# Order of the PSUM evacuations on the Scalar engine in the software-pipelined first cross-attention phase

A Trainium2 kernel in raw Bass, reviewed for correctness before it was run.

## The reference

~~~python
import numpy as np
import jax
import jax.numpy as jnp
def _softmax(x, axis=-1):
    return jax.nn.softmax(x, axis=axis)
def _gelu(x):
    return jax.nn.gelu(x, approximate=True)
def _silu(x):
    return jax.nn.silu(x)
def _sigmoid(x):
    return jax.nn.sigmoid(x)
def _layernorm(x, axis=-1, eps=1e-05):
    m = jnp.mean(x, axis=axis, keepdims=True)
    v = jnp.var(x, axis=axis, keepdims=True)
    return (x - m) / jnp.sqrt(v + eps)
def _scatter_add(tgt, idx, src, axis=0):
    return tgt.at[idx].add(src)
def _segment_sum(src, seg, n):
    return jax.ops.segment_sum(src, seg, n)
kernel_name = 'mk_xattn_ffn_d2_seqx_r8_39718b'
def setup_inputs(seed: int=0):
    np.random.seed(seed)
    _w = jnp.asarray
    def _rec_inputs():
        import jax
        import jax.numpy as jnp
        _rk = jax.random.key(seed)
        x = 7.22e-05 + 1 * jax.random.normal(jax.random.fold_in(_rk, 1), (64, 128, 128), jnp.float32)
        _lenS = 128 - jax.random.randint(jax.random.fold_in(_rk, 7), (64,), 0, max(1, 128 // 4) + 1, jnp.int32)
        _lenS2 = 77 - jax.random.randint(jax.random.fold_in(_rk, 8), (64,), 0, max(1, 77 // 4) + 1, jnp.int32)
        _ctx_1024P = jax.random.normal(jax.random.fold_in(_rk, 11), (64, 16, 128), jnp.float32)
        _ctx_1024c = jax.random.dirichlet(jax.random.fold_in(_rk, 511), 0.3 * jnp.ones((16,), jnp.float32), (64, 77))
        _ctx_1024t = jnp.einsum('bsk,bkd->bsd', _ctx_1024c, _ctx_1024P)
        _ctx_1024t = _ctx_1024t * jax.lax.rsqrt(jnp.mean(jnp.square(_ctx_1024t)) + 1e-12) * 0.953939
        ctx_1024 = 4.13588e-05 + 0.999923 * (_ctx_1024t + 0.3 * jax.random.normal(jax.random.fold_in(_rk, 611), (64, 77, 128), jnp.float32))
        return (x, ctx_1024)
    x, ctx_1024 = _rec_inputs()
    def _L0_xattn_setup():
        import jax, jax.numpy as jnp
        import numpy as np
        H = 16
        D_K = 128
        D_V = 128
        D_MODEL = 128
        B = 4
        S = 256
        def _split_heads(x):
            b, s, d = x.shape
            return x.reshape(b, s, H, d // H).transpose(0, 2, 1, 3)
        key = jax.random.key(seed)
        ks = jax.random.split(key, 11)
        sc_in = 1.0 / np.sqrt(D_MODEL).astype(np.float32)
        sc_k = 1.0 / np.sqrt(D_K).astype(np.float32)
        return {'queries': jax.random.normal(ks[0], (B, S, D_MODEL), jnp.float32), 'keys': jax.random.normal(ks[1], (B, S, D_MODEL), jnp.float32), 'values': jax.random.normal(ks[2], (B, S, D_MODEL), jnp.float32), 'Wq': jax.random.normal(ks[3], (D_MODEL, D_K), jnp.float32) * sc_in, 'bq': jnp.zeros((D_K,), jnp.float32), 'Wk': jax.random.normal(ks[4], (D_MODEL, D_K), jnp.float32) * sc_in, 'bk': jnp.zeros((D_K,), jnp.float32), 'Wv': jax.random.normal(ks[5], (D_MODEL, D_V), jnp.float32) * sc_in, 'bv': jnp.zeros((D_V,), jnp.float32), 'Wo': jax.random.normal(ks[6], (D_K, D_MODEL), jnp.float32) * sc_k, 'bo': jnp.zeros((D_MODEL,), jnp.float32)}
    _L0_xattn_all = _L0_xattn_setup()
    _L0_xattn_in = {k: v for k, v in _L0_xattn_all.items() if k in ('Wq', 'bq', 'Wk', 'bk', 'Wv', 'bv', 'Wo', 'bo')}
    del _L0_xattn_all
    def _L0_ffn_setup():
        import jax, jax.numpy as jnp
        import numpy as np
        EMB = 128
        FF = 4 * EMB
        def _ternary(w):
            scale = jnp.maximum(jnp.mean(jnp.abs(w)), 1e-08)
            w_t = jnp.clip(jnp.round(w / scale), -1.0, 1.0)
            return w + jax.lax.stop_gradient(w_t - w)
        key = jax.random.key(seed)
        kx, k1, k2, kb1, kb2 = jax.random.split(key, 5)
        x = jax.random.normal(kx, (4, 256, EMB), dtype=jnp.float32)
        lim1 = 1.0 / np.sqrt(EMB)
        lim2 = 1.0 / np.sqrt(FF)
        W1 = jax.random.uniform(k1, (FF, EMB), jnp.float32, -lim1, lim1)
        b1 = jax.random.uniform(kb1, (FF,), jnp.float32, -lim1, lim1)
        W2 = jax.random.uniform(k2, (EMB, FF), jnp.float32, -lim2, lim2)
        b2 = jax.random.uniform(kb2, (EMB,), jnp.float32, -lim2, lim2)
        return {'x': x, 'W1': W1, 'b1': b1, 'W2': W2, 'b2': b2}
    _L0_ffn_all = _L0_ffn_setup()
    _L0_ffn_in = {k: v for k, v in _L0_ffn_all.items() if k in ('W1', 'b1', 'W2', 'b2')}
    del _L0_ffn_all
    def _L1_xattn_setup():
        import jax, jax.numpy as jnp
        import numpy as np
        IN_CH = 128
        ATT_DIM = 128
        B, L1, L2 = (8, 256, 256)
        key = jax.random.key(seed)
        ks = jax.random.split(key, 8)
        s = 1.0 / np.sqrt(IN_CH)
        return {'input_1': jax.random.normal(ks[0], (B, L1, IN_CH), dtype=jnp.float32), 'input_2': jax.random.normal(ks[1], (B, L2, IN_CH), dtype=jnp.float32), 'Wq': jax.random.uniform(ks[2], (IN_CH, ATT_DIM), jnp.float32, -s, s), 'bq': jnp.zeros((ATT_DIM,), jnp.float32), 'Wk': jax.random.uniform(ks[3], (IN_CH, ATT_DIM), jnp.float32, -s, s), 'bk': jnp.zeros((ATT_DIM,), jnp.float32), 'Wv': jax.random.uniform(ks[4], (IN_CH, ATT_DIM), jnp.float32, -s, s), 'bv': jnp.zeros((ATT_DIM,), jnp.float32)}
    _L1_xattn_all = _L1_xattn_setup()
    _L1_xattn_in = {k: v for k, v in _L1_xattn_all.items() if k in ('Wq', 'bq', 'Wk', 'bk', 'Wv', 'bv')}
    del _L1_xattn_all
    def _L1_ffn_setup():
        import jax, jax.numpy as jnp
        import numpy as np
        TOP_K = 2
        key = jax.random.key(seed)
        ks = jax.random.split(key, 6)
        B, S, D, U, E = (4, 128, 128, 512, 8)
        return {'x': jax.random.normal(ks[0], (B, S, D), dtype=jnp.float32), 'w_up': jax.random.normal(ks[1], (E, U, D), dtype=jnp.float32), 'w_down': jax.random.normal(ks[2], (E, D, U), dtype=jnp.float32), 'b_up': jax.random.normal(ks[3], (E, U), dtype=jnp.float32), 'b_down': jax.random.normal(ks[4], (E, D), dtype=jnp.float32), 'w_router': jax.random.normal(ks[5], (E, D), dtype=jnp.float32)}
    _L1_ffn_all = _L1_ffn_setup()
    _L1_ffn_in = {k: v for k, v in _L1_ffn_all.items() if k in ('w_up', 'w_down', 'b_up', 'b_down', 'w_router')}
    del _L1_ffn_all
    return {'x': x, 'ctx_1024': ctx_1024, 'L0_xattn_Wq': _L0_xattn_in['Wq'], 'L0_xattn_bq': _L0_xattn_in['bq'], 'L0_xattn_Wk': _L0_xattn_in['Wk'], 'L0_xattn_bk': _L0_xattn_in['bk'], 'L0_xattn_Wv': _L0_xattn_in['Wv'], 'L0_xattn_bv': _L0_xattn_in['bv'], 'L0_xattn_Wo': _L0_xattn_in['Wo'], 'L0_xattn_bo': _L0_xattn_in['bo'], 'L0_ffn_W1': _L0_ffn_in['W1'], 'L0_ffn_b1': _L0_ffn_in['b1'], 'L0_ffn_W2': _L0_ffn_in['W2'], 'L0_ffn_b2': _L0_ffn_in['b2'], 'L1_xattn_Wq': _L1_xattn_in['Wq'], 'L1_xattn_bq': _L1_xattn_in['bq'], 'L1_xattn_Wk': _L1_xattn_in['Wk'], 'L1_xattn_bk': _L1_xattn_in['bk'], 'L1_xattn_Wv': _L1_xattn_in['Wv'], 'L1_xattn_bv': _L1_xattn_in['bv'], 'L1_ffn_w_up': _L1_ffn_in['w_up'], 'L1_ffn_w_down': _L1_ffn_in['w_down'], 'L1_ffn_b_up': _L1_ffn_in['b_up'], 'L1_ffn_b_down': _L1_ffn_in['b_down'], 'L1_ffn_w_router': _L1_ffn_in['w_router']}
def reference(x, ctx_1024, L0_xattn_Wq, L0_xattn_bq, L0_xattn_Wk, L0_xattn_bk, L0_xattn_Wv, L0_xattn_bv, L0_xattn_Wo, L0_xattn_bo, L0_ffn_W1, L0_ffn_b1, L0_ffn_W2, L0_ffn_b2, L1_xattn_Wq, L1_xattn_bq, L1_xattn_Wk, L1_xattn_bk, L1_xattn_Wv, L1_xattn_bv, L1_ffn_w_up, L1_ffn_w_down, L1_ffn_b_up, L1_ffn_b_down, L1_ffn_w_router):
    import jax
    import jax.numpy as jnp
    def _L0_xattn_ref(queries, keys, values, Wq, bq, Wk, bk, Wv, bv, Wo, bo):
        import jax, jax.numpy as jnp
        import numpy as np
        H = 16
        D_K = 128
        D_V = 128
        D_MODEL = 128
        B = 4
        S = 256
        def _split_heads(x):
            b, s, d = x.shape
            return x.reshape(b, s, H, d // H).transpose(0, 2, 1, 3)
        q = _split_heads(queries @ Wq + bq)
        k = _split_heads(keys @ Wk + bk)
        v = _split_heads(values @ Wv + bv)
        scores = jnp.einsum('bhqd,bhkd->bhqk', q, k) / jnp.sqrt(jnp.float32(D_K))
        weights = jax.nn.softmax(scores, axis=-1)
        o = jnp.einsum('bhqk,bhkd->bhqd', weights, v)
        b_, h_, s_, dh = o.shape
        o = o.transpose(0, 2, 1, 3).reshape(b_, s_, D_K)
        return o @ Wo + bo
    def _L0_ffn_ref(x, W1, b1, W2, b2):
        import jax, jax.numpy as jnp
        import numpy as np
        EMB = 128
        FF = 4 * EMB
        def _ternary(w):
            scale = jnp.maximum(jnp.mean(jnp.abs(w)), 1e-08)
            w_t = jnp.clip(jnp.round(w / scale), -1.0, 1.0)
            return w + jax.lax.stop_gradient(w_t - w)
        h = jnp.einsum('bsd,fd->bsf', x, _ternary(W1)) + b1
        h = jax.nn.gelu(h, approximate=False)
        out = jnp.einsum('bsf,df->bsd', h, _ternary(W2)) + b2
        return out
    def _L1_xattn_ref(input_1, input_2, Wq, bq, Wk, bk, Wv, bv):
        import jax, jax.numpy as jnp
        import numpy as np
        IN_CH = 128
        ATT_DIM = 128
        B, L1, L2 = (8, 256, 256)
        scale = 1.0 / np.sqrt(ATT_DIM).astype(np.float32)
        Q = jnp.einsum('bld,de->ble', input_1, Wq) + bq
        K = jnp.einsum('bld,de->ble', input_2, Wk) + bk
        V = jnp.einsum('bld,de->ble', input_2, Wv) + bv
        scores = jnp.einsum('bqd,bkd->bqk', Q, K) * scale
        scores = jnp.clip(scores, -100.0, 100.0)
        weights = jax.nn.softmax(scores, axis=-1)
        return jnp.einsum('bqk,bkd->bqd', weights, V)
    def _L1_ffn_ref(x, w_up, w_down, b_up, b_down, w_router):
        import jax, jax.numpy as jnp
        import numpy as np
        TOP_K = 2
        logits = jnp.einsum('bsd,ed->bse', x, w_router)
        top_vals, top_idx = jax.lax.top_k(logits, TOP_K)
        router_weights = jax.nn.softmax(top_vals, axis=-1)
        up = jnp.einsum('eud,bsd->bseu', w_up, x) + b_up
        h = jax.nn.gelu(up, approximate=False)
        down = jnp.einsum('edu,bseu->bsed', w_down, h) + b_down
        sel = jnp.take_along_axis(down, top_idx[..., None], axis=2)
        return jnp.einsum('bskd,bsk->bsd', sel, router_weights)
    x = x + _L0_xattn_ref(_layernorm(x, axis=-1), ctx_1024, ctx_1024, L0_xattn_Wq, L0_xattn_bq, L0_xattn_Wk, L0_xattn_bk, L0_xattn_Wv, L0_xattn_bv, L0_xattn_Wo, L0_xattn_bo)
    x = x + _L0_ffn_ref(_layernorm(x, axis=-1), L0_ffn_W1, L0_ffn_b1, L0_ffn_W2, L0_ffn_b2)
    x = x + _L1_xattn_ref(_layernorm(x, axis=-1), ctx_1024, L1_xattn_Wq, L1_xattn_bq, L1_xattn_Wk, L1_xattn_bk, L1_xattn_Wv, L1_xattn_bv)
    x = x + _L1_ffn_ref(_layernorm(x, axis=-1), L1_ffn_w_up, L1_ffn_w_down, L1_ffn_b_up, L1_ffn_b_down, L1_ffn_w_router)
    return x
_drawn_inputs = setup_inputs
def setup_inputs(seed=0):
    import zlib
    import numpy as np
    out = dict(_drawn_inputs(seed))
    spreads = {'L0_xattn_bq': (0.0, 0.399),
     'L0_xattn_bk': (0.0, 2.0),
     'L0_xattn_bv': (0.0, 0.1),
     'L0_xattn_bo': (0.0, 0.1),
     'L1_xattn_bq': (0.0, 0.8),
     'L1_xattn_bk': (0.0, 2.0),
     'L1_xattn_bv': (0.0, 2.0)}
    factors = {'L0_ffn_b1': 4.394,
     'L0_ffn_b2': 64.0,
     'L1_xattn_Wq': 8.0,
     'L1_xattn_Wk': 8.0,
     'L1_xattn_Wv': 6.229,
     'L1_ffn_b_down': 8.0}
    for name, (base, spread) in spreads.items():
        noise = np.random.default_rng([zlib.crc32(name.encode()), seed]).standard_normal(out[name].shape)
        drawn = base * np.exp(spread * noise) if base else spread * noise
        out[name] = jnp.asarray(drawn.astype(out[name].dtype))
    for name, factor in factors.items():
        out[name] = (out[name] * factor).astype(out[name].dtype)
    return out
~~~

## The kernel before

This version deadlocked:

~~~text
DeadlockException: Deadlock detected!
simulate(): machine quiescent with 13 timeline(s) still parked — deadlock:
  core 0 I-1063: parked on SemWait { wait: SyncWait { sync_type: semaphore, id: 141, ant_name: Some("a_oT_done"), wait_mode: sem_ge_reg, wait_value: None, wait_reg: Some("Activation_tmp_1032") }, receive_overhead_ns: 4 }
  core 0 I-226: parked on SemWait { wait: SyncWait { sync_type: semaphore, id: 125, ant_name: Some("a_kparts_done"), wait_mode: sem_ge_reg, wait_value: None, wait_reg: Some("Pool_tmp_223") }, receive_overhead_ns: 35 }
  core 0 I-227: parked on DeviceAcquire { device: Engine { engine: Pool, component: WAIT_STAGE }, role: OTHER, parts: DeviceParts { mask: 65535, mode: 0 } }
  core 0 I-228: parked on DeviceAcquire { device: Engine { engine: Pool, component: WAIT_STAGE }, role: OTHER, parts: DeviceParts { mask: 65535, mode: 0 } }
  core 0 I-229: parked on DeviceAcquire { device: Engine { engine: Pool, component: WAIT_STAGE }, role: OTHER, parts: DeviceParts { mask: 65535, mode: 0 } }
  core 0 I-230: parked on DeviceAcquire { device: Engine { engine: Pool, component: WAIT_STAGE }, role: OTHER, parts: DeviceParts { mask: 65535, mode: 0 } }
  core 0 I-231: parked on DeviceAcquire { device: Engine { engine: Pool, component: WAIT_STAGE }, role: OTHER, parts: DeviceParts { mask: 65535, mode: 0 } }
  core 0 I-232: parked on DeviceAcquire { device: Engine { engine: Pool, component: WAIT_STAGE }, role: OTHER, parts: DeviceParts { mask: 65535, mode: 0 } }
[cut]
~~~

Parts that the change does not touch are left out, as marked.

~~~python
from contextlib import ExitStack
import numpy as np
import concourse.bass as bass
from concourse import mybir
F32 = mybir.dt.float32
F32R = mybir.dt.float32r
BF16 = mybir.dt.bfloat16
U32 = mybir.dt.uint32
I32 = mybir.dt.int32
ALU = mybir.AluOpType
ACT = mybir.ActivationFunctionType
AX_X = mybir.AxisListType.X
B, S, D = 64, 128, 128
KEYS = 77
HEADS, DH = 16, 8
FF = 512
E = 8
GB = 4
G = B // GB
HH = HEADS // 2
CH = 5
UNITS = 2 * GB
FLAT = CH * 128
SLOTS = 3
FC = FF // 128
EPS = 1e-5
ROW = D + 2
TT = 256
TB = TT // 128
TILES = (2 * B * S + E * (TT - 1)) // TT // 2 * 2 + 2
REGION = B * S + TT
SPARE = E * REGION
KMAX = B * S // TT
WCOLS = 2 * FF + FC + D
HIGH = 0xFFFFF000
SCALE = 1.0 / float(np.sqrt(np.float32(128.0)))
# ... lines 37 to 43 left out
PACK = {}
# ... lines 45 to 51 left out
PACK_COLS = _at
def build(nc, x, ctxT, pack, sel, identb, weights, before, tokens, padding, out, phases="ABCD"):
    with ExitStack() as stack:
        def sb(name, shape, dt=F32):
            return stack.enter_context(nc.sbuf_tensor(name, shape, dt))
        def sem(name):
            return stack.enter_context(nc.semaphore(name))
        X = sb("X", [128, B, D])
# ... lines 60 to 79 left out
        if "C" in phases:
            rows = nc.dram_tensor("rows", (SPARE + TT, ROW), F32, kind="Internal").ap()
# ... lines 82 to 106 left out
def attention0(nc, sem, x, ctxT, X, xg, P, selm, idb, halves, epsilons, passed, params_in):
    with ExitStack() as stack:
        def sb(name, shape, dt=F32):
            return stack.enter_context(nc.sbuf_tensor(name, shape, dt))
        def ps(name, shape, dt=F32):
            return stack.enter_context(nc.psum_tensor(name, shape, dt))
# ... lines 113 to 184 left out
        with nc.Block() as block:
# ... lines 186 to 213 left out
                    nc.gpsimd.tensor_tensor(veps[:], mv[:, :, 1], epsilons[:], ALU.add).then_inc(veps_done, 1)
                    pool.wait_ge(veps_done, g + 1)
                    nc.gpsimd.tensor_tensor(rstd[:], veps[:], halves[:], ALU.pow).then_inc(rstd_done, 1)
                    pool.wait_ge(xn_done, GB * g + GB)
                    nc.gpsimd.tensor_tensor(xg(g), xg(g), P("bo0").unsqueeze(1).to_broadcast([128, GB, D]),
                                            ALU.add).then_inc(bo_added, 1)
                def spread_keys(g, p):
                    if later(g, 2):
                        pool.wait_ge(s_done, UNITS * (g - 1))
                    for b in range(GB):
                        for a in range(2):
                            if b == 0:
                                pool.wait_ge(kparts_done, 2 * g + a + 1)
                            nc.gpsimd.tensor_tensor(
                                kbd[p][:, b, a, 0:HH * KEYS].rearrange("p (h k) -> p h k", h=HH),
                                kparts[:, a, b, :].unsqueeze(1).to_broadcast([128, HH, KEYS]),
                                P("kmask").unsqueeze(2).to_broadcast([128, HH, KEYS]), ALU.mult).then_inc(kbd_done, 1)
                norm(0)
                spread_keys(0, 0)
                def step(g, p):
                    norm(g + 1)
                    spread_keys(g + 1, 1 - p)
                over_groups(pool, lambda g: step(g, 0), step, lambda g: None)
            @block.vector
            def _(dve):
                for p in range(2):
                    dve.wait_ge(consts, 4)
                    for c in range(CH):
                        at = (DH + 1) * first_head(c)
                        ones = vx[p][:, c, :, at:at + SLOTS * (DH + 1)].rearrange("p n (s e) -> p n s e", e=DH + 1)
                        nc.vector.tensor_copy(ones[:, :, :, DH], P("vmask")[:, c * SLOTS:(c + 1) * SLOTS].unsqueeze(1)
                                              .to_broadcast([128, GB * 2, SLOTS])).then_inc(ones_set, 1)
                def stats_of(g, p, again):
                    hold(dve, x_in[p], 16 * (again + 1), passed)
                    for b in range(GB):
                        nc.vector.bn_stats(stats[:, b, :], xg(g, b)).then_inc(stats_done, 1)
                    hold(dve, stats_done, GB * g + GB, passed)
                    for b in range(GB):
                        nc.vector.bn_aggr(mv[:, b, :], stats[:, b, :]).then_inc(aggr_done, 1)
                def normalise(g):
                    dve.wait_ge(rstd_done, g + 1)
                    if later(g, 1):
                        dve.wait_ge(xT_done, g)
                    for b in range(GB):
                        nc.vector.tensor_scalar(xn[:, b, :], xg(g, b), mv[:, b, 0:1], rstd[:, b:b + 1],
                                                ALU.subtract, ALU.mult).then_inc(xn_done, 1)
                def keep_values(g, p, part):
                    dve.wait_ge(v_done, 3 * g + part + 1)
                    if later(g, 2) and part == 0:
                        dve.wait_ge(pv_done, UNITS * (g - 1))
                    for k, c in enumerate(range(2 * part, min(2 * part + 2, CH))):
                        at = (DH + 1) * first_head(c)
                        nc.vector.tensor_tensor(
                            vx[p][:, c, :, at:at + SLOTS * (DH + 1)].rearrange("p n (s e) -> p n s e", e=DH + 1)[:, :, :, 0:DH],
                            psM[:, k * 192:(k + 1) * 192].rearrange("p (n s e) -> p n s e", s=SLOTS, e=DH),
                            P("vmask")[:, c * SLOTS:(c + 1) * SLOTS].unsqueeze(1).unsqueeze(3)
                            .to_broadcast([128, GB * 2, SLOTS, DH]), ALU.mult).then_inc(v_kept, 1)
                def split_keys(g, a):
                    dve.wait_ge(k_kept, 2 * g + a + 1)
                    if later(g, 1):
                        dve.wait_ge(kbd_done, 2 * GB * g)
                    nc.vector.tensor_scalar(kparts[:, a].bitcast(U32), kT[:, a].bitcast(U32), HIGH, None,
                                            ALU.bitwise_and).then_inc(kcut_done, 1)
                    dve.wait_ge(kcut_done, 2 * g + a + 1)
                    nc.vector.tensor_tensor(kparts[64:128, a], kT[64:128, a], kparts[64:128, a],
                                            ALU.subtract).then_inc(kparts_done, 1)
                def split_queries(g, p, a):
                    dve.wait_ge(q_kept, 2 * g + a + 1)
                    if later(2 * g + a, 1):
                        dve.wait_ge(qh_done, 2 * g + a)
                    nc.vector.tensor_scalar(qcut[:].bitcast(U32), qT[:].bitcast(U32), HIGH, None,
                                            ALU.bitwise_and).then_inc(qcut_done, 1)
                    dve.wait_ge(qcut_done, 2 * g + a + 1)
                    nc.vector.tensor_tensor(ql[p][a][:], qT[:], qcut[:], ALU.subtract).then_inc(ql_done, 1)
                def shift(g, u):
                    n = UNITS * g + u
                    scores = psS[:, :, 0:HH // 2 * KEYS].rearrange("p a (h k) -> p a h k", k=KEYS)
                    dve.wait_ge(s_done, n + 1)
                    nc.vector.tensor_reduce(most[:], scores, AX_X, ALU.max).then_inc(max_done, 1)
                    dve.wait_ge(max_done, n + 1)
                    if later(n, 2):
                        dve.wait_ge(exp_done, n - 1)
                    nc.vector.tensor_tensor(shifted[u % 2][:].rearrange("p (a h k) -> p a h k", a=2, k=KEYS), scores,
                                            most[:].rearrange("p (a h) -> p a h", a=2).unsqueeze(3)
                                            .to_broadcast([128, 2, HH // 2, KEYS]), ALU.subtract).then_inc(shift_done, 1)
                def divide(g, b):
                    k = GB * g + b
                    dve.wait_ge(pv_done, 2 * k + 2)
                    acc = psO[:, 0:256].rearrange("p (a c) -> p a c", a=2)[:, :, 0:HH * (DH + 1)].rearrange(
                        "p a (h e) -> p a h e", e=DH + 1)
                    nc.vector.reciprocal(rden[:], acc[:, :, :, DH]).then_inc(rden_done, 1)
                    dve.wait_ge(rden_done, k + 1)
                    if later(g, 1):
                        dve.wait_ge(oT_done, g)
                    nc.vector.tensor_tensor(o[:, b, :].rearrange("p (a h e) -> p a h e", a=2, e=DH),
                                            acc[:, :, :, 0:DH],
                                            rden[:].unsqueeze(3).to_broadcast([128, 2, HH, DH]),
                                            ALU.mult).then_inc(o_done, 1)
                def residual(g):
                    dve.wait_ge(wo_done, g + 1)
                    dve.wait_ge(bo_added, g + 1)
                    nc.vector.tensor_tensor(xg(g), xg(g), psM[:].rearrange("p (b d) -> p b d", d=D),
                                            ALU.add).then_inc(x_done, 1)
                stats_of(0, 0, 0)
                normalise(0)
                for a in range(2):
                    split_keys(0, a)
                for a in range(2):
                    split_queries(0, 0, a)
                for part in range(3):
                    keep_values(0, 0, part)
                shift(0, 0)
                def step(g, p, again_next, prev=True, nxt=True):
                    for u in range(UNITS):
                        if u < UNITS - 1:
                            shift(g, u + 1)
                        elif nxt:
                            shift(g + 1, 0)
                        if u % 2 == 0 and (prev or u):
                            divide(g if u else g - 1, (u // 2 - 1) % GB)
                        if u == 0 and nxt:
                            stats_of(g + 1, 1 - p, again_next)
                        if u in (1, 2) and nxt:
                            split_keys(g + 1, u - 1)
                        if u == 1 and nxt:
                            normalise(g + 1)
                        if u == 3 and prev:
                            residual(g - 1)
                        if u in (4, 5) and nxt:
                            split_queries(g + 1, 1 - p, u - 4)
                        if u == 6 and nxt:
                            keep_values(g + 1, 1 - p, 0)
                            keep_values(g + 1, 1 - p, 1)
                        if u == 7 and nxt:
                            keep_values(g + 1, 1 - p, 2)
                step(0, 0, 0, prev=False)
                with dve.Fori(0, G // 2 - 1) as h:
                    step(2 * h + 1, 1, h + 1)
                    step(2 * h + 2, 0, h + 1)
                step(G - 1, 1, 0, nxt=False)
                divide(G - 1, GB - 1)
                residual(G - 1)
            @block.scalar
            def _(act):
                def keep_xT(g):
                    act.wait_ge(xT_done, g + 1)
                    if later(g, 1):
                        act.wait_ge(q_done, 2 * g)
                    nc.scalar.copy(xnT[:], psM[:]).then_inc(xT_kept, 1)
                def keep_q(g, p, a):
                    act.wait_ge(q_done, 2 * g + a + 1)
                    if later(2 * g + a, 1):
                        act.wait_ge(ql_done, 2 * g + a)
                    nc.scalar.activation(qT[:], psM[:], ACT.Identity, bias=P("bq0")[:, a:a + 1]).then_inc(q_kept, 1)
                def keep_qh(g, p, a):
                    act.wait_ge(qcut_done, 2 * g + a + 1)
                    if later(g, 2) and a == 0:
                        act.wait_ge(s_done, UNITS * (g - 1))
                    nc.scalar.copy(qh[p][a][:], qcut[:]).then_inc(qh_done, 1)
                def keep_k(g, a):
                    act.wait_ge(k_done, 2 * g + a + 1)
                    if later(g, 1):
                        act.wait_ge(kparts_done, 2 * g - 1 + a)
                    nc.scalar.activation(kT[:, a], psM[:, 0:GB * KEYS].rearrange("p (b k) -> p b k", k=KEYS),
                                         ACT.Identity, bias=P("bk0")[:, a:a + 1]).then_inc(k_kept, 1)
                def keep_vals(g):
                    act.wait_ge(vals_done, g + 1)
                    if later(g, 1):
                        act.wait_ge(v_done, 3 * g)
                    nc.scalar.copy(vals[:, :, 0:D], psM[0:KEYS, :].rearrange("p (b d) -> p b d", d=D)).then_inc(vals_kept, 1)
                def exponentials(g, u):
                    n = UNITS * g + u
                    act.wait_ge(shift_done, n + 1)
                    if later(n, 2):
                        act.wait_ge(pT_done, n - 1)
                    nc.scalar.activation(probs[u % 2][:, 0:HH * KEYS], shifted[u % 2][:], ACT.Exp,
                                         scale=SCALE).then_inc(exp_done, 1)
                def keep_pT(g, u):
                    n = UNITS * g + u
                    act.wait_ge(pT_done, n + 1)
                    if later(n, 2):
                        act.wait_ge(pv_done, n - 1)
                    nc.scalar.copy(probsT[u % 2][:], psT[u % 2][:, 0:FLAT]).then_inc(pT_kept, 1)
                def keep_oT(g):
                    act.wait_ge(oT_done, g + 1)
                    if later(g, 1):
                        act.wait_ge(wo_done, g)
                    nc.scalar.activation(oT[:], psM[:], ACT.Identity, bias=P("bv0")).then_inc(oT_kept, 1)
                for a in range(2):
                    keep_k(0, a)
                keep_xT(0)
                for a in range(2):
                    keep_q(0, 0, a)
                    keep_qh(0, 0, a)
                keep_vals(0)
                act.wait_ge(consts, 7)
                exponentials(0, 0)
                def step(g, p, prev=True, nxt=True):
                    for u in range(UNITS):
                        keep_pT(g, u)
                        if u == 1 and prev:
                            keep_oT(g - 1)
                        if u < UNITS - 1:
                            exponentials(g, u + 1)
                        elif nxt:
                            exponentials(g + 1, 0)
                        if nxt:
                            if u < 2:
                                keep_k(g + 1, u)
                            if u == 2:
                                keep_xT(g + 1)
                            if u in (4, 5):
                                keep_q(g + 1, 1 - p, u - 4)
                                keep_qh(g + 1, 1 - p, u - 4)
                            if u == 5:
                                keep_vals(g + 1)
                over_groups(act, lambda g: step(g, 0, prev=False), step, lambda g: step(g, 1, nxt=False))
                keep_oT(G - 1)
            @block.tensor
            def _(pe):
                mm = nc.tensor.matmul
                def transpose_x(g):
                    pe.wait_ge(xn_done, GB * g + GB)
                    for b in range(GB):
                        last = nc.tensor.transpose(psM[:, b * S:(b + 1) * S], xn[:, b, :], P("ident"))
                    last.then_inc(xT_done, 1)
                def queries(g, a):
                    pe.wait_ge(xT_kept, g + 1)
                    if a:
                        pe.wait_ge(q_kept, 2 * g + 1)
                    mm(psM[:], P("Wq0")[:, a * D:(a + 1) * D], xnT[:], start=True, stop=True).then_inc(q_done, 1)
                def keys(g, p, a, again):
                    if a:
                        pe.wait_ge(k_kept, 2 * g + 1)
                    else:
                        pe.wait_ge(ctx_in[p], 16 * (again + 1))
                        if later(g, 1):
                            pe.wait_ge(v_kept, CH * g)
                    mm(psM[:, 0:GB * KEYS], P("Wk0")[:, a * D:(a + 1) * D], ctx[:, p],
                       start=True, stop=True).then_inc(k_done, 1)
                def project_values(g, p):
                    pe.wait_ge(q_kept, 2 * g + 2)
                    for b in range(GB):
                        last = mm(psM[0:KEYS, b * D:(b + 1) * D], ctx[:, p, b, :], P("Wv0"), start=True, stop=True)
                    last.then_inc(vals_done, 1)
                def values(g, part):
                    pe.wait_ge(vals_kept, g + 1)
                    if part:
                        pe.wait_ge(v_kept, CH * g + 2 * part)
                    for k, c in enumerate(range(2 * part, min(2 * part + 2, CH))):
                        for half in range(2):
                            at = D // 2 * half + DH * first_head(c)
                            last = mm(psM[:, k * 192:(k + 1) * 192].rearrange("p (b a e) -> p b a e", b=GB, a=2)[:, :, half, :],
                                      P("rowsel")[0:KEYS, c * 128:(c + 1) * 128], vals[:, :, at:at + SLOTS * DH],
                                      start=True, stop=True)
                    last.then_inc(v_done, 1)
                def scores(g, p, u):
                    n = UNITS * g + u
                    b, half = u // 2, u % 2
                    pe.wait_ge(kbd_done, 2 * GB * g + u + 1)
                    if u < 2:
                        pe.wait_ge(qh_done, 2 * g + u + 1)
                        pe.wait_ge(ql_done, 2 * g + u + 1)
                    if later(n, 1):
                        pe.wait_ge(shift_done, n)
                    for part, q in enumerate((qh, ql)):
                        for a in range(2):
                            last = mm(psS[:, a, 0:HH // 2 * KEYS], q[p][half][:, b * S:(b + 1) * S],
                                      kbd[p][:, b, half, a * HH // 2 * KEYS:(a + 1) * HH // 2 * KEYS],
                                      start=part == 0, stop=part == 1)
                    last.then_inc(s_done, 1)
                def transpose_probs(g, u):
                    n = UNITS * g + u
                    pe.wait_ge(exp_done, n + 1)
                    if later(n, 2):
                        pe.wait_ge(pT_kept, n - 1)
                    for c in range(CH):
                        last = nc.tensor.transpose(psT[u % 2][:, c * 128:(c + 1) * 128],
                                                   probs[u % 2][:, c * 128:(c + 1) * 128], P("ident"))
                    last.then_inc(pT_done, 1)
                def weigh(g, p, u):
                    n = UNITS * g + u
                    b, half = u // 2, u % 2
                    pe.wait_ge(pT_kept, n + 1)
                    if half == 0:
                        if b == 0:
                            pe.wait_ge(v_kept, CH * g + CH)
                        if later(n, 1):
                            pe.wait_ge(o_done, GB * g + b)
                    for c in range(CH):
                        last = mm(psO[:, half * 128:(half + 1) * 128], probsT[u % 2][:, c * 128:(c + 1) * 128],
                                  vx[p][:, c, 2 * b + half, :], start=c == 0, stop=c == CH - 1)
                    last.then_inc(pv_done, 1)
                def transpose_o(g):
                    pe.wait_ge(o_done, GB * g + GB)
                    for b in range(GB):
                        last = nc.tensor.transpose(psM[:, b * S:(b + 1) * S], o[:, b, :], P("ident"))
                    last.then_inc(oT_done, 1)
                def project(g):
                    pe.wait_ge(oT_kept, g + 1)
                    for b in range(GB):
                        last = mm(psM[:, b * D:(b + 1) * D], oT[:, b * S:(b + 1) * S], P("Wo0"), start=True, stop=True)
                    last.then_inc(wo_done, 1)
                pe.wait_ge(consts, 7)
                pe.wait_ge(ones_set, 2 * CH)
                for a in range(2):
                    keys(0, 0, a, 0)
                pe.wait_ge(k_kept, 2)
                transpose_x(0)
                for a in range(2):
                    queries(0, a)
                project_values(0, 0)
                for part in range(3):
                    values(0, part)
                scores(0, 0, 0)
                def step(g, p, again_next, prev=True, nxt=True):
                    for u in range(UNITS):
                        if u < UNITS - 1:
                            scores(g, p, u + 1)
                        elif nxt:
                            scores(g + 1, 1 - p, 0)
                        transpose_probs(g, u)
                        if u:
                            weigh(g, p, u - 1)
                        elif prev:
                            weigh(g - 1, 1 - p, UNITS - 1)
                        if nxt:
                            if u < 2:
                                keys(g + 1, 1 - p, u, again_next)
                        if u == 1 and prev:
                            if nxt:
                                pe.wait_ge(k_kept, 2 * g + 4)
                            else:
                                pe.wait_ge(v_kept, CH * g + CH)
                            transpose_o(g - 1)
                        if u == 2 and nxt:
                            if prev:
                                pe.wait_ge(oT_kept, g)
                            else:
                                pe.wait_ge(k_kept, 2 * g + 4)
                            transpose_x(g + 1)
                        if u == 3 and prev:
                            if nxt:
                                pe.wait_ge(xT_kept, g + 2)
                            project(g - 1)
                        if nxt:
                            if u == 4:
                                if prev:
                                    pe.wait_ge(x_done, g)
                                queries(g + 1, 0)
                            if u == 5:
                                queries(g + 1, 1)
                                project_values(g + 1, 1 - p)
                            if u == 6:
                                values(g + 1, 0)
                                values(g + 1, 1)
                            if u == 7:
                                values(g + 1, 2)
                step(0, 0, 0, prev=False)
                with pe.Fori(0, G // 2 - 1) as h:
                    step(2 * h + 1, 1, h + 1)
                    step(2 * h + 2, 0, h + 1)
                step(G - 1, 1, 0, nxt=False)
                weigh(G - 1, 1, UNITS - 1)
                transpose_o(G - 1)
                project(G - 1)
def ternary(nc, sem, sb, P):
    absum = sb("t_absum", [128, 2])
    half = sb("t_half", [128, 2])
    neg = sb("t_neg", [128, 2])
    up = sb("t_up", [128, FF])
    down = sb("t_down", [128, FF])
    step_done = sem("t_step_done")
    summed = sem("t_summed")
    with ExitStack() as stack:
        total = stack.enter_context(nc.psum_tensor("t_total", [128, 2], F32))
        with nc.Block() as block:
            @block.tensor
            def _(pe):
                pe.wait_ge(step_done, 2)
                nc.tensor.matmul(total[:], P("ones"), absum[:], start=True, stop=True).then_inc(summed, 1)
            @block.vector
            def _(dve):
                for j, name in enumerate(("W1T", "W2T")):
                    nc.vector.tensor_reduce(absum[:, j:j + 1], P(name), AX_X, ALU.add,
                                            apply_absolute_value=True).then_inc(step_done, 1)
                dve.wait_ge(summed, 1)
                nc.vector.tensor_scalar(half[:], total[:], 1.0 / (D * FF), 1e-8, ALU.mult, ALU.max).then_inc(step_done, 1)
                dve.wait_ge(step_done, 3)
                nc.vector.tensor_scalar(neg[:], half[:], -0.5, None, ALU.mult).then_inc(step_done, 1)
                dve.wait_ge(step_done, 4)
                nc.vector.tensor_scalar(half[:], half[:], 0.5, None, ALU.mult).then_inc(step_done, 1)
                n = 5
                for j, name in enumerate(("W1T", "W2T")):
                    w = P(name)
                    dve.wait_ge(step_done, n)
                    nc.vector.tensor_scalar(up[:], w, half[:, j:j + 1], None, ALU.is_gt).then_inc(step_done, 1)
                    nc.vector.tensor_scalar(down[:], w, neg[:, j:j + 1], None, ALU.is_lt).then_inc(step_done, 1)
                    dve.wait_ge(step_done, n + 2)
                    nc.vector.tensor_tensor(up[:], up[:], down[:], ALU.subtract).then_inc(step_done, 1)
                    dve.wait_ge(step_done, n + 3)
                    nc.vector.tensor_tensor(up[:], up[:], w, ALU.subtract).then_inc(step_done, 1)
                    dve.wait_ge(step_done, n + 4)
                    nc.vector.tensor_tensor(w, w, up[:], ALU.add).then_inc(step_done, 1)
                    n += 5
                dve.wait_ge(step_done, n)
def feed_forward0(nc, sem, X, xg, P, halves, epsilons, passed):
    with ExitStack() as stack:
        def sb(name, shape, dt=F32):
            return stack.enter_context(nc.sbuf_tensor(name, shape, dt))
        def ps(name, shape, dt=F32):
            return stack.enter_context(nc.psum_tensor(name, shape, dt))
# ... lines 626 to 657 left out
        with nc.Block() as block:
# ... lines 659 to 702 left out
            def _(act):
# ... lines 704 to 708 left out
                def gelu(g, p, c):
                    act.wait_ge(up_done, FC * g + c + 1)
                    if later(g, 2) and c == 0:
                        act.wait_ge(down_done, g - 1)
                    nc.scalar.activation(hT[p][:, c, :], psU[c][:], ACT.Gelu, bias=P("b1")[:, c:c + 1]).then_inc(gelu_done, 1)
# ... lines 714 to 762 left out
def attention1(nc, sem, ctxT, X, xg, P, halves, epsilons, passed, before, tokens, padding, rows, fill, out):
    with ExitStack() as stack:
        def sb(name, shape, dt=F32):
            return stack.enter_context(nc.sbuf_tensor(name, shape, dt))
        def ps(name, shape, dt=F32):
            return stack.enter_context(nc.psum_tensor(name, shape, dt))
# ... lines 769 to 1132 left out
def experts(nc, sem, P, passed, weights, padding, rows, fill, out):
    with ExitStack() as stack:
        def sb(name, shape, dt=F32):
            return stack.enter_context(nc.sbuf_tensor(name, shape, dt))
        def ps(name, shape, dt=F32):
            return stack.enter_context(nc.psum_tensor(name, shape, dt))
        start_row = nc.dram_tensor("start_row", (128, 2), I32, kind="Internal").ap()
# ... lines 1140 to 1228 left out
        with nc.Block() as block:
# ... lines 1230 to 1276 left out
            def _(act):
# ... lines 1278 to 1282 left out
                def gelu(t, k, c):
                    act.wait_ge(up_done, FC * t + c + 1)
                    if later(t, 2) and c == 0:
                        act.wait_ge(down_done, t - 1)
                    nc.scalar.activation(hT[k % 2][:, c, :], psU[c][:, 0:TT], ACT.Gelu,
# ... lines 1288 to 1365 left out
def kernel(x, ctx_1024, L0_xattn_Wq, L0_xattn_bq, L0_xattn_Wk, L0_xattn_bk, L0_xattn_Wv, L0_xattn_bv, L0_xattn_Wo,
# ... lines 1367 to 1409 left out
    aps = [nc.dram_tensor(k, v.shape, _mybir.dt.from_np(v.dtype), kind="ExternalInput").ap() for k, v in arrays.items()]
    out = nc.dram_tensor("out", (B * S + TT, D), F32, kind="ExternalOutput").ap()
# ... lines 1412 to 1417 left out
~~~

## The change

While group g is being scored and weighed, the first attention phase also projects keys, queries and values for group g+1 and finishes the output projection of group g-1. All of these take turns in the single PSUM tile `psM`. The Scalar engine is to empty `psM` in the order in which the Tensor engine fills it: both key halves of the next group first, then the transposed output of the previous group. `keep_k(g + 1, u)` therefore now precedes `keep_oT(g - 1)` in each unit.

~~~diff
--- before.py
+++ after.py
@@ -410,17 +410,17 @@
                 exponentials(0, 0)
                 def step(g, p, prev=True, nxt=True):
                     for u in range(UNITS):
                         keep_pT(g, u)
-                        if u == 1 and prev:
-                            keep_oT(g - 1)
                         if u < UNITS - 1:
                             exponentials(g, u + 1)
                         elif nxt:
                             exponentials(g + 1, 0)
+                        if nxt and u < 2:
+                            keep_k(g + 1, u)
+                        if u == 1 and prev:
+                            keep_oT(g - 1)
                         if nxt:
-                            if u < 2:
-                                keep_k(g + 1, u)
                             if u == 2:
                                 keep_xT(g + 1)
                             if u in (4, 5):
                                 keep_q(g + 1, 1 - p, u - 4)
~~~

## The check

The check is the build for the chip, then a run in the instruction-level simulator with its race detector on. The run must end, and the outputs must be finite and agree with the reference within bounds. The ways it can end:

A. it passes
B. a data race: two accesses to the same memory (SBUF, PSUM or DRAM) that nothing orders, a PSUM bank conflict among them
C. a semaphore race: a wait that different increments can meet, or an increment or clear that is not ordered with a wait and can change what the wait sees
D. deadlock or hang: instructions wait on each other for ever, whether the build finds the cycle, the simulator stops, or the run times out
E. NaN or inf turns up in an output or on the way
F. wrong values: finite, but they differ from the reference by more than the check allows
G. a read of memory that was never written or still holds another tile's data, or an access out of bounds
H. the build refuses the kernel: no space, an operand or instruction that the hardware rules do not allow, or a check of the builder such as low-precision accumulation
I. the chip stops the program with an error

## The review, before the run

**The old cycle.** At u=1 the Tensor engine issues `keys(g+1, 1)`, then `pe.wait_ge(k_kept, 2 * g + 4)`, then `transpose_o(g - 1)`. The Scalar engine stood at `keep_oT(g-1)`, waiting on `oT_done`, ahead of the `keep_k(g+1, 1)` that would bring `k_kept` to 2g+4. This fits the report: ACT parked on `a_oT_done`, Pool on `kparts_done`. The new ACT order at u=1 is `keep_pT`, `exponentials(g, 2)`, `keep_k(g+1, 1)`, `keep_oT(g-1)`.

**Is there a second cycle? Trip through a steady step:**
- u=0: `keep_k(g+1,0)` needs `keys(g+1,0)`. That needs `v_kept >= 5(g+1)`, met by the DVE in step g-1.
- u=1: `exponentials(g,2)` needs `shift(g,2)`, first in the DVE's u=1, which needs `scores(g,2)`, first in PE's u=1. `keep_k(g+1,1)` needs `kparts_done >= 2g+2`, from the previous step. `keep_oT` needs `wo_done >= g-1`, also earlier.
- u=2: `transpose_x` needs `oT_kept >= g` and `normalise(g+1)`. The latter needs Pool's `rstd`, and Pool has already finished `spread_keys(g)`.
- u=3: `project(g-1)` needs `xT_kept >= g+2`. `residual(g-1)` follows with `wo_done` and `bo_added`.
- u=4 and 5: `queries(g+1,0)` needs `x_done >= g`. `keep_q(g+1,1)` needs `ql_done >= 2g+3`, from the DVE's u=4. `project_values` needs `q_kept >= 2g+4`.
- u=6 and 7: parts 1 and 2 of `values` wait for `v_kept` at 5(g+1)+2 and +4. `keep_values` gives 2, 2 and 1 increments, which totals CH=5.

No wait points forward. Step 0 has no `keep_oT`, and PE uses `k_kept >= 4` before `transpose_x(1)`. The last step has no `keep_k`; PE uses `v_kept >= CH*g+CH` before `transpose_o(G-2)`, and the final `keep_oT(G-1)` follows the loop. In the first loop trip `keep_oT(0)` asks for `wo_done >= 0`, which is harmless.

**`psM`, one bank with many users.** Every new writer waits for the previous reader: `v_kept`, `k_kept` twice, `oT_kept`, `xT_kept`, `x_done`, `q_kept` twice, `vals_kept`, `v_kept` twice. The final `transpose_o(G-1)` has no direct `x_done` wait. `o_done >= 4G` comes from a DVE instruction behind `residual(G-2)` in the same FIFO, so the read is over.

**Other buffers, found safe.**
- `kT[:, a]`: rewritten after `kparts_done >= 2g-1+a`, the subtract that read it last.
- `kparts`: rewritten after `kbd_done >= 8g`. `kbd[p]`: after `s_done >= 8(g-1)`.
- `oT`: rewritten after the earlier `project`. `o`: after `oT_done >= g`.
- `probs`, `shifted`, `probsT`, `psT`: two slots each, guarded by count n-1.
- `psS`: `shift_done >= n`. `psO`: `o_done >= GB*g+b`.
- `qT`, `qcut`, `qh`: guarded by `ql_done`, `qh_done` and `s_done`. `ql` is safe through the `s_done` waits in earlier `shift` calls.
- Each compute semaphore in view is incremented by one engine, in program order.

**PSUM accumulation.** The PSUM page says a starting matmul clears the written-bits of its whole bank. The interleaved pairs in `scores` use `psS[:, 0]` and `psS[:, 1]`, apparently one bank each. The two halves in `psO` run one after the other, and `psM` holds only single-matmul groups. No group is broken.

**Numerics and shapes.** The edit changes no operand, shape or instruction, only ACT order.

**Least trust.** The scoring of groups 2 to 15, the final step and the later phases were not reached by the reported run. Top-2 routing in the last layer is sensitive to small errors. The `ctx` loads and the start of `norm` are out of view; a reload keyed to `vals_done` would close.

Chances: A 0.68, B 0.08, C 0.03, D 0.06, E 0.02, F 0.09, G 0.02, H 0.01, I 0.01.

Forecast: A

## The result

The version passed the check.

## Why

**What the earlier run decides.** In the failed version the Scalar engine's unit 1 ran `keep_pT(g, 1)`, `keep_oT(g - 1)`, `exponentials(g, 2)`, `keep_k(g + 1, 1)`. The Tensor engine's unit 1 ran `keys(g + 1, 1)`, then `pe.wait_ge(k_kept, 2 * g + 4)`, then `transpose_o(g - 1)`.

`keep_oT(g - 1)` waited for `oT_done` to reach g. The only instruction that could raise it stood behind the `k_kept` wait. The count 2g+4 comes from `keep_k(g + 1, 1)`, which stood behind `keep_oT`.

The report shows an Activation register waiting on `a_oT_done`. The Scalar engine's only waits on that semaphore are in `keep_oT`. The first step with `prev` and `nxt` both true is g=1, so the cycle closes there.

**Why the new order holds.** `psM` is filled in a steady step by keys 0, keys 1, transposed output, transposed x, the output projection, queries 0, queries 1, the value projection and the three parts of `values`. The Scalar engine now empties its share in that order: `keep_k` at u=0 and u=1, `keep_oT` at u=1, `keep_xT` at u=2, `keep_q` at u=4 and 5, `keep_vals` at u=5.

At g=1 the numbers are these:
- `keys(2, 1)` needs `k_kept` 5, which `keep_k(2, 0)` gives at u=0.
- `keep_k(2, 1)` needs `k_done` 6 and `kparts_done` 4. The first comes from `keys(2, 1)`, the second from the step before.
- `keep_k(2, 1)` then brings `k_kept` to 6, which is 2g+4, and `transpose_o(0)` runs.

**The exponentials.** `exponentials(g, 2)` now stands before `keep_oT`. It needs `shift(g, 2)`, the first item of the Vector engine's u=1, fed by `scores(g, 2)`, the first item of the Tensor engine's u=1. Neither depends on the output transpose of group g-1.

**The two ends.** Step 0 has `prev=False`, so it has no `keep_oT`. The last step has `nxt=False`, so it has no `keep_k`, and there the Tensor engine waits on `pe.wait_ge(v_kept, CH * g + CH)` instead.

**`psM` stays ordered.** The change removed no wait. `k_kept` keeps `transpose_o` off the second key half until it has been read. `oT_kept` does the same for `transpose_x`, and `x_done` for `queries`.

**Slips that would break it (not run).**
- Dropping the `k_kept` wait, in place of the reorder, would end the cycle, but `transpose_o` would overwrite the second key half before `keep_k(g + 1, 1)`, which stands behind `keep_oT` in that order, reads it: the keys would be wrong. Nothing would then hold `transpose_x` off that read either, which is a race.
- Moving `keep_oT` behind `keep_xT` at u=2 would close a new cycle. `keep_xT` would come first and wait for `transpose_x`, which stands behind `pe.wait_ge(oT_kept, g)`, which the later `keep_oT` would have to raise.

**Not settled.** The pass gives no error size, so the numerical margin is unknown, and that of the top-2 routing with it. It also gives no timing. The hidden lines, such as the `ctx` loads and the start of `norm`, are shown sound only by the pass.

## On a chip

A simulator pass does not show that the chip raises no `PSUM_COLLISION`, which the Trainium skill's PSUM page describes for two engines on one bank and quadrant at once; the semaphore waits in the code are what should prevent it. How far the result on a chip is from the simulated one rests on nothing shown.

## The review in hindsight

The deciding step was to place both engines' unit 1 side by side. The review saw that `keep_oT(g-1)` had stood ahead of the `keep_k(g+1, 1)` that brings `k_kept` to 2g+4. It then walked the new order unit by unit to look for a second cycle, and treated the first and last steps on their own.

It also closed the one `psM` handover without a direct wait, the final `transpose_o(G-1)`, through `o_done` and the Vector engine's order.

One gap is real but small. "No wait points forward" is stated without tracing `divide(g-1, 3)`, which opens the Vector engine's u=0 work behind `shift(g, 1)`. It needs `pv_done` 8g, from `weigh(g-1, 7)` in the Tensor engine's u=0. That in turn needs `pT_kept` 8g, which the Scalar engine gave at the end of step g-1. The chain points backward. The wait of `divide(g, 0)` at u=2 for `oT_done` g was not traced for a cycle either; it is met by `transpose_o(g - 1)` in the Tensor engine's u=1. Neither wait breaks the claim.

## What to carry to other kernels

When several stages share one PSUM tile, write down the order in which it is filled and compare it with the order in which each in-order engine empties it; a mismatch is a deadlock as soon as the waits that protect the tile are complete. Repair such a cycle by matching the orders, and keep the wait that guards the overwrite. Then recount the first and last trips, where some stages are absent and other waits stand in for them.
